# A change to a kernel

A Trainium2 kernel in Tile for eight cores. Each change is traced through the code before it is run; then its result is given, and at the end why.

## The inputs

From the reference program:

~~~python
kernel_name = 'mk_flamingo_gated_d1_seqx_r8_07eef5'
~~~

The reference program's inputs, by name, type and shape, before any split over the cores:

~~~text
x: bfloat16 [4, 256, 256]
ctx_512: bfloat16 [4, 1601, 64]
g_xattn: bfloat16 [1]
g_ffn: bfloat16 [1]
L0_xattn_Wq: bfloat16 [2048, 256]
L0_xattn_w_kc_q: bfloat16 [16, 128, 192]
L0_xattn_w_kc_kv: bfloat16 [16, 128, 64]
L0_xattn_W_qr: bfloat16 [16, 192, 64]
L0_xattn_W_kr: bfloat16 [16, 64, 64]
L0_xattn_Wo: bfloat16 [256, 2048]
L0_ffn_w1: bfloat16 [1024, 256]
L0_ffn_g1: bfloat16 [256]
L0_ffn_w2: bfloat16 [1024, 256]
L0_ffn_g2: bfloat16 [256]
L0_ffn_w3: bfloat16 [256, 1024]
L0_ffn_g3: bfloat16 [1024]
~~~

## The kernel

This version passes the check below.

~~~python
import math
import ml_dtypes
import numpy as np
import concourse.bass as bass
import concourse.tile as tile
from concourse import mybir
from concourse.masks import make_identity
F = mybir.dt.float32
B = mybir.dt.bfloat16
H16 = mybir.dt.float16
ACT = mybir.ActivationFunctionType
OP = mybir.AluOpType
X = mybir.AxisListType.X
ALL = ("core_a", "core_b", "hbm")
MAGIC = 1536.0
NT = 13
R = 124
L = 1601
C0 = 4
C1 = 9
def input_shard_spec():
    return {
        "x": (("core_a", "core_b"), "hbm", None),
        "ctx_512": (("core_a", "core_b"), None, None),
        "L0_xattn_Wq": (ALL, None),
        "L0_xattn_w_kc_q": (ALL, None, None),
        "L0_xattn_w_kc_kv": (ALL, None, None),
        "L0_xattn_W_qr": (ALL, None, None),
        "L0_xattn_W_kr": (ALL, None, None),
        "L0_xattn_Wo": (None, ALL),
        "L0_ffn_w1": (ALL, None),
        "L0_ffn_w2": (ALL, None),
        "L0_ffn_w3": (None, ALL),
    }
def _rows():
    p, t = np.meshgrid(np.arange(R), np.arange(NT), indexing="ij")
    return np.where(p < R - 1, NT * p + t, L - NT + t)
def _rope_table():
    inv = (1.0 / 10000.0 ** (np.arange(0, 64, 2, dtype=np.float32) / 64)).astype(np.float32)
    f = np.arange(L, dtype=np.float32)[:, None] * inv[None, :]
    sin = np.repeat(np.sin(f), 2, axis=-1)
    cos = np.repeat(np.cos(f), 2, axis=-1)
    sin[:, :32] = -sin[:, :32]
    tab = np.stack([cos, sin], axis=1)[_rows()]
    return np.ascontiguousarray(tab).astype(ml_dtypes.bfloat16)
def kernel(tc, ins, outs):
    nc = tc.nc
    groups = [list(range(8))]
    x_in = ins["x"][0, :, :]
    ctx_in = ins["ctx_512"][0, :, :]
    rope_d = nc.inline_tensor(_rope_table(), name="rope_c")
    with tc.sbuf_pool(name="sb", bufs=1) as sb, tc.sbuf_pool(name="pp", bufs=3) as ppool, tc.psum_pool(
        name="ps", bufs=1
    ) as ps:
        def s_tile(dtype=F):
            return ps.tile([128, 1024] if dtype == F else [128, 2048], dtype, tag="s", bufs=2, name="s")
        def b_tile(tag, dtype=F):
            return ps.tile([128, 512] if dtype == F else [128, 1024], dtype, tag=tag, name=tag)
        def flat(ap):
            names = "abcd"[: len(ap.shape) - 1]
            return ap.rearrange("p %s -> p (%s)" % (" ".join(names), " ".join(names)))
        order = tc.manual_schedule(
            engines={
                mybir.EngineType.PE,
                mybir.EngineType.DVE,
                mybir.EngineType.Activation,
                mybir.EngineType.Pool,
                mybir.EngineType.SP,
            }
        )
        order.__enter__()
        dz = sb.tile([128, 512], B, name="dz")
        nc.vector.memset(dz[:], 0.0)
        warm_t = [None]
        def warm_bank(tag):
            warm_t[0] = s_tile() if tag == "s" else b_tile(tag)
        def warm(n, cols, rhs=None):
            for _ in range(n):
                nc.tensor.matmul(
                    warm_t[0][:, 0:cols], dz[:, 0:128], dz[:, 0:cols] if rhs is None else rhs,
                    start=True, stop=True, skip_group_check=True,
                )
        warm_bank("avC")
        warm(5, 512)
        wq = sb.tile([128, 2, 256], B, name="wq")
        kcq = sb.tile([128, 2, 192], B, name="kcq")
        wqr = sb.tile([96, 2, 2, 64], B, name="wqr")
        wkr = sb.tile([128, 64], B, name="wkr")
        xt = sb.tile([128, 256], B, name="xt")
        kv = sb.tile([R, NT, 64], B, name="kv")
        rope = sb.tile([R, NT, 2, 64], B, name="rope")
        gx = sb.tile([128, 2], B, name="gx")
        g12 = sb.tile([128, 2, 256], B, name="g12")
        g3 = sb.tile([128, 1024], B, name="g3")
        kckv = sb.tile([128, 2, 64], B, name="kckv")
        wo = sb.tile([128, 2, 256], B, name="wo")
        wf = sb.tile([128, 3, 256], B, name="wf")
        ident = sb.tile([128, 128], B, name="ident")
        nc.sync.dma_start(out=wqr[:], in_=ins["L0_xattn_W_qr"][:, :, :].rearrange("h (p c) r -> p h c r", c=2))
        nc.scalar.dma_start(
            out=kcq[:],
            in_=ins["L0_xattn_w_kc_q"][:, :, :].rearrange("h k q -> (h k) q").rearrange("(p s) q -> p s q", s=2),
        )
        nc.gpsimd.dma_start(out=wkr[:], in_=ins["L0_xattn_W_kr"][:, :, :].rearrange("h d r -> (h d) r"))
        nc.sync.dma_start(out=wq[:], in_=ins["L0_xattn_Wq"][:, :].rearrange("(p s) d -> p s d", s=2))
        nc.scalar.dma_start(out=xt[:], in_=x_in)
        nc.gpsimd.dma_start(
            out=kv[R - 1 : R, :, :], in_=ctx_in[L - NT : L, :].rearrange("(p t) d -> p t d", p=1)
        )
        kv_src = ctx_in[0 : NT * (R - 1), :].rearrange("(p t) d -> p t d", t=NT)
        nc.sync.dma_start(out=kv[0 : R - 1, 0:C0, :], in_=kv_src[:, 0:C0, :])
        nc.scalar.preload_act_table_set("natural_log_exp_and_others")
        nc.sync.dma_start(out=rope[:, 0:C0], in_=rope_d[:, 0:C0, :, :])
        nc.sync.dma_start(out=kv[0 : R - 1, C0:NT, :], in_=kv_src[:, C0:NT, :])
        nc.sync.dma_start(out=rope[:, C0:NT], in_=rope_d[:, C0:NT, :, :])
        nc.sync.dma_start(out=wo[:], in_=ins["L0_xattn_Wo"][:, :].rearrange("(c p) k -> p c k", c=2))
        nc.sync.dma_start(out=kckv[:], in_=ins["L0_xattn_w_kc_kv"][:, :, :].rearrange("h k d -> k h d"))
        nc.sync.dma_start(out=wf[:, 0, :], in_=ins["L0_ffn_w1"][:, :])
        nc.sync.dma_start(out=wf[:, 1, :], in_=ins["L0_ffn_w2"][:, :])
        nc.sync.dma_start(
            out=wf[:, 2, :].rearrange("p (c k) -> p c k", c=2),
            in_=ins["L0_ffn_w3"][:, :].rearrange("(c p) k -> p c k", c=2),
        )
        nc.sync.dma_start(out=gx[:, 0:1], in_=ins["g_xattn"][:].partition_broadcast(128))
        nc.sync.dma_start(out=gx[:, 1:2], in_=ins["g_ffn"][:].partition_broadcast(128))
        for j, nm in enumerate(("L0_ffn_g1", "L0_ffn_g2")):
            nc.sync.dma_start(out=g12[:, j, :], in_=ins[nm][:].partition_broadcast(128))
        nc.sync.dma_start(out=g3[:], in_=ins["L0_ffn_g3"][:].partition_broadcast(128))
        make_identity(nc, ident[:])
        cst = sb.tile([128, 4], F, name="cst")
        for i, v in enumerate((1e-5, 1e-13, 0.5, -0.5)):
            nc.gpsimd.memset(cst[:, i : i + 1], v)
        magic = sb.tile([128, 1], F, name="magic")
        nc.gpsimd.memset(magic[:], MAGIC)
        lnk = sb.tile([128, 1], F, name="lnk")
        nc.gpsimd.memset(lnk[:], math.log(1.27e6))
        nmagic = sb.tile([128, 1], F, name="nmagic")
        nc.gpsimd.memset(nmagic[:], -MAGIC)
        kva = sb.tile([R, NT, 66], B, name="kva")
        nc.gpsimd.memset(kva[:, :, 64:66], 1.0)
        ones = sb.tile([128, 128], F, name="ones")
        nc.gpsimd.memset(ones[:], 1.0 / 262144.0)
        identh = sb.tile([128, 128], H16, name="identh")
        aown = sb.tile([128, 2, 128], B, name="aown")
        aev = sb.tile([128, 8, 2, 128], B, name="aev")
        bown = sb.tile([128, 1024], B, name="bown")
        bev = sb.tile([128, 8, 1024], B, name="bev")
        wabs = sb.tile([128, 3], F, name="wabs")
        sev = sb.tile([128, 8, 3], F, name="sev")
        wsend = sb.tile([128, 768], B, name="wsend")
        wev = sb.tile([128, 8, 768], B, name="wev")
        pid_v = nc.vector.partition_id()
        pid_g = nc.gpsimd.partition_id()
        coll = tc.collective(replica_groups=groups, shared_outs=[aev[:], sev[:], bev[:], wev[:]], sems=4)
        cc = coll.__enter__()
        sa, ss, sbb, sw = cc.sems
        st1 = sb.tile([128, 6], F, name="st1")
        mv1 = sb.tile([128, 2], F, name="mv1")
        rs1 = sb.tile([128, 2], F, name="rs1")
        xn = sb.tile([128, 256], B, name="xn")
        xnT = sb.tile([128, 2, 128], B, name="xnT")
        t1 = sb.tile([R, NT, 64], B, name="t1")
        t2 = sb.tile([R, NT, 64], B, name="t2")
        kvT = sb.tile([128, NT, 128], B, name="kvT")
        qT = sb.tile([128, 8, 128], B, name="qT")
        c1 = sb.tile([96, 2, 2, 256], B, name="c1")
        wT = sb.tile([128, 320], B, name="wT")
        m1 = sb.tile([96, 2, 128], B, name="m1")
        def rope_sin(t0, t1_):
            ts = slice(t0, t1_)
            nc.gpsimd.tensor_tensor(t2[:, ts, 0:32], kv[:, ts, 32:64], rope[:, ts, 1, 0:32], op=OP.mult)
            nc.gpsimd.tensor_tensor(t2[:, ts, 32:64], kv[:, ts, 0:32], rope[:, ts, 1, 32:64], op=OP.mult)
        def rope_cos(t0, t1_):
            ts = slice(t0, t1_)
            nc.vector.tensor_tensor(t1[:, ts, :], kv[:, ts, :], rope[:, ts, 0, :], op=OP.mult)
        def rope_add(t0, t1_):
            ts = slice(t0, t1_)
            nc.vector.tensor_tensor(kva[:, ts, 0:64], t1[:, ts, :], t2[:, ts, :], op=OP.add)
        def kvt_mm(t0, t1_, tag):
            kp = b_tile(tag, B)
            for t in range(t0, t1_):
                for j in range(2):
                    nc.tensor.transpose(
                        kp[64 * j : 64 * (j + 1), 128 * (t - t0) : 128 * (t - t0) + R], kva[:, t, 0:64], ident[0:R, 0:R]
                    )
            return kp[:, 0 : 128 * (t1_ - t0)].rearrange("p (t c) -> p t c", c=128)[:, :, 0:R]
        wtp0 = b_tile("m", B)
        for h in range(2):
            nc.tensor.transpose(
                wtp0[:, 128 + 96 * h : 128 + 96 * (h + 1)],
                wqr[:, h, :, :].rearrange("p c r -> p (c r)"),
                ident[0:96, 0:96],
            )
        nc.tensor.transpose(wtp0[0:64, 0:128], wkr[:], ident[:])
        nc.tensor.transpose(wtp0[64:128, 0:128], wkr[:], ident[:])
        nc.vector.tensor_copy(wT[:], wtp0[:, 0:320])
        c1p = [b_tile("avA"), b_tile("avB")]
        for c in range(2):
            for s in range(2):
                for h in range(2):
                    nc.tensor.matmul(
                        c1p[h][0:96, 256 * c : 256 * (c + 1)],
                        kcq[64 * h : 64 * (h + 1), s, c::2],
                        wq[64 * h : 64 * (h + 1), s, :],
                        start=(s == 0),
                        stop=(s == 1),
                    )
        m1p, m1q = s_tile(), s_tile()
        for h in range(2):
            for c, mp in ((0, m1p), (1, m1q)):
                nc.tensor.matmul(
                    mp[0:96, 64 * h : 64 * (h + 1)],
                    wT[64 * c : 64 * (c + 1), 128 + 96 * h : 128 + 96 * (h + 1)],
                    wT[64 * c : 64 * (c + 1), 64 * h : 64 * (h + 1)],
                    start=True,
                    stop=True,
                )
        nc.vector.bn_stats(st1[:], xt[:])
        nc.vector.bn_aggr(mv1[:], st1[:])
        nc.scalar.activation(rs1[:, 0:1], mv1[:, 1:2], ACT.Ln, bias=cst[:, 0:1])
        nc.vector.tensor_copy(flat(c1[:, 1]), c1p[1][0:96, :])
        nc.scalar.copy(flat(c1[:, 0]), c1p[0][0:96, :])
        nc.scalar.copy(m1[:, 1, :], m1q[0:96, 0:128])
        nc.vector.tensor_copy(m1[:, 0, :], m1p[0:96, 0:128])
        nc.scalar.activation(rs1[:, 1:2], rs1[:, 0:1], ACT.Exp, scale=-0.5)
        rope_sin(0, C0)
        rope_cos(0, C0)
        nc.vector.tensor_scalar(xn[:], xt[:], mv1[:, 0:1], rs1[:, 1:2], op0=OP.subtract, op1=OP.mult)
        rope_add(0, C0)
        warm(1, 256)
        ap_ = b_tile("avA")
        for h in range(2):
            for dc in range(2):
                for c in range(2):
                    nc.tensor.matmul(
                        ap_[:, 128 * dc + 64 * h : 128 * dc + 64 * (h + 1)],
                        c1[:, h, c, 128 * dc : 128 * (dc + 1)],
                        m1[:, c, 64 * h : 64 * (h + 1)],
                        start=(c == 0),
                        stop=(c == 1),
                    )
        xtp = b_tile("m", B)
        for c in range(2):
            nc.tensor.transpose(xtp[:, 128 * c : 128 * (c + 1)], xn[:, 128 * c : 128 * (c + 1)], ident[:])
        nc.scalar.copy(flat(xnT[:]), xtp[:, 0:256])
        nc.vector.tensor_copy(flat(aown[:]), ap_[:, 0:256])
        rope_cos(C0, C1)
        rope_sin(C0, C1)
        gt = sb.tile([128, 2], F, name="gt")
        gate = sb.tile([128, 2], F, name="gate")
        cc.remote_dma_broadcast_einops(
            aev[:].rearrange("p r c d -> p r (c d)"), flat(aown[:]), remote_sem=sa, repeat="R p f -> S p R f"
        )
        rope_sin(C1, NT)
        warm(2, 256)
        nc.scalar.copy(kvT[:, 0:C0, 0:R], kvt_mm(0, C0, "avB"))
        nc.gpsimd.tensor_scalar(gt[:], gx[:], 40.0, None, op0=OP.min)
        nc.scalar.activation(gt[:], gt[:], ACT.Exp, scale=2.0)
        nc.gpsimd.tensor_scalar(gt[:], gt[:], 1.0, None, op0=OP.add)
        qop = b_tile("m")
        for c in range(2):
            nc.tensor.matmul(qop[:, 0:128], aown[:, c, :], xnT[:, c, :], start=(c == 0), stop=(c == 1))
        rope_add(C0, C1)
        nc.vector.tensor_copy(qT[:, 0, :], qop[:, 0:128])
        kvt1 = kvt_mm(C0, C1, "avC")
        rope_cos(C1, NT)
        nc.gpsimd.tensor_copy(identh[:], ident[:])
        items = [(0, t) for t in range(NT)]
        items += [(j, t) for t in range(NT) for j in (1, 2)]
        items += [(j, t) for t in range(NT) for j in (3, 4)]
        items += [(j, t) for t in range(NT) for j in (5, 6)] + [(7, t) for t in range(NT)]
        units = [items[4 * u : 4 * u + 4] for u in range(len(items) // 4)]
        s_of, p_of = {}, {}
        ctxn = sb.tile([128, 16, 64], B, name="ctxn")
        rden = sb.tile([128, 16], F, name="rden")
        ctxT = sb.tile([128, 8, 128], B, name="ctxT")
        first_of_bank = set()
        banks = {}
        def scores(u):
            st = s_of[u] = s_tile()
            it = units[u]
            i = 0
            while i < 4:
                n = 1
                while i + n < 4 and it[i + n] == (it[i][0] + n, it[i][1]):
                    n += 1
                j, t = it[i]
                for par in range(2):
                    nc.tensor.matmul(
                        st[0:R, 512 * par + 128 * i : 512 * par + 128 * (i + n)],
                        kvT[64 * par : 64 * (par + 1), t, 0:R],
                        qT[64 * par : 64 * (par + 1), j : j + n, :],
                        start=True,
                        stop=True,
                    )
                i += n
        def exps(u):
            p = p_of[u] = ppool.tile([R, 2, 4, 128], B, name="p")
            nc.scalar.activation(flat(p[:]), s_of.pop(u)[0:R, :], ACT.Exp)
        def where(j):
            if j < 3:
                return "avA", 2 * j
            if j < 5:
                return "avB", 2 * (j - 3)
            return "avA2", 2 * (j - 5)
        def av(u):
            p = p_of.pop(u)
            for i, (j, t) in enumerate(units[u]):
                rows = R if t >= NT - 2 else R - 1
                key, o = where(j)
                fresh = key not in banks
                if fresh:
                    banks[key] = b_tile(key[0:3])
                for par in range(2):
                    nc.tensor.matmul(
                        banks[key][:, 65 * (o + par) : 65 * (o + par + 1)],
                        p[0:rows, par, i, :],
                        kva[0:rows, t, 0:65],
                        start=fresh and par == 0,
                        stop=t == NT - 1,
                        skip_group_check=True,
                    )
        def normalise(j0, n):
            key, o = where(j0)
            a3 = banks[key][:, 65 * o : 65 * (o + 2 * n)].rearrange("p (j d) -> p j d", d=65)
            hs = slice(2 * j0, 2 * (j0 + n))
            nc.vector.reciprocal(rden[:, hs].unsqueeze(2), a3[:, :, 64:65])
            nc.vector.tensor_tensor(
                ctxn[:, hs, :], a3[:, :, 0:64], rden[:, hs].unsqueeze(2).to_broadcast([128, 2 * n, 64]), op=OP.mult
            )
        def ctx_t(j0, n):
            cp = b_tile("m", B)
            for i in range(n):
                j = j0 + i
                nc.tensor.transpose(cp[:, 128 * i : 128 * (i + 1)], flat(ctxn[:, 2 * j : 2 * j + 2, :]), ident[:])
            nc.vector.tensor_copy(flat(ctxT[:, j0 : j0 + n, :]), cp[:, 0 : 128 * n])
        def b_of(j):
            return bown[:, :] if j == 0 else bev[:, j - 1, :]
        scores(0)
        warm_bank("avB")
        warm(3, 512)
        exps(0)
        nc.vector.tensor_copy(kvT[:, C0:C1, 0:R], kvt1)
        rope_add(C1, NT)
        scores(1)
        kvt2 = kvt_mm(C1, NT, "avB")
        cc.wait_inc(sa, 16, acquire=[aev[:]])
        nc.vector.tensor_copy(aev[:, bass.ds(pid_v, 1), :, :], aev[:, 7:8, :, :])
        nc.vector.tensor_copy(kvT[:, C1:NT, 0:R], kvt2)
        def q_of(tag, j0, n):
            qp = b_tile(tag)
            for i in range(n):
                for c in range(2):
                    nc.tensor.matmul(
                        qp[:, 128 * i : 128 * (i + 1)], aev[:, j0 - 1 + i, c, :], xnT[:, c, :], start=(c == 0), stop=(c == 1)
                    )
            nc.vector.tensor_copy(flat(qT[:, j0 : j0 + n, :]), qp[:, 0 : 128 * n])
        q_of("m", 1, 2)
        ath = sb.tile([128, 3], F, name="ath")
        woT = sb.tile([128, 2, 256], B, name="woT")
        b32 = sb.tile([128, 256], F, name="b32")
        bs = sb.tile([128, 1], F, name="bs")
        def out_weights_a():
            wop = b_tile("m", B)
            for h in range(2):
                for c in range(2):
                    nc.tensor.transpose(
                        wop[:, (2 * h + c) * 128 : (2 * h + c + 1) * 128], wo[:, c, 128 * h : 128 * (h + 1)], ident[:]
                    )
            nc.vector.tensor_copy(flat(woT[:]), wop[:, 0:512])
        def gates():
            nc.vector.reciprocal(gt[:], gt[:])
            nc.gpsimd.tensor_scalar(gate[:], gt[:], -2.0, 1.0, op0=OP.mult, op1=OP.add)
        def out_weights_b():
            bp = b_tile("m")
            for h in range(2):
                nc.tensor.matmul(bp[64 * h : 64 * (h + 1), 0:256], kckv[:, h, :], woT[:, h, :], start=True, stop=True)
            nc.vector.tensor_scalar(
                b32[:], bp[:, 0:256], gate[:, 0:1], None, op0=OP.mult, op1=OP.add, accum_out=bs[:]
            )
            nc.gpsimd.tensor_copy(bown[:, 768:1024], b32[:])
            nc.vector.tensor_scalar(bs[:], bs[:], 1.0 / 256.0, None, op0=OP.mult)
            for j in range(2):
                nc.vector.scalar_tensor_tensor(
                    bown[:, 256 * j : 256 * (j + 1)], b32[:], bs[:], g12[:, j, :], op0=OP.subtract, op1=OP.mult
                )
            nc.vector.tensor_scalar(bown[:, 512:768], b32[:], bs[:], None, op0=OP.subtract)
            cc.remote_dma_broadcast_einops(bev[:], bown[:], remote_sem=sbb, repeat="R p f -> S p R f")
        smean = sb.tile([128, 3], F, name="smean")
        def weight_means():
            for j in range(3):
                nc.vector.tensor_reduce(
                    wabs[:, j : j + 1], wf[:, j, :], axis=X, op=OP.add, apply_absolute_value=True
                )
            cc.remote_dma_broadcast_einops(sev[:], wabs[:], remote_sem=ss, repeat="R p f -> S p R f")
        def ternary():
            cc.wait_inc(ss, 16, acquire=[sev[:]])
            ssum = sb.tile([128, 3], F, name="ssum")
            nc.vector.tensor_reduce(ssum[:], sev[:].rearrange("p r j -> p j r"), axis=X, op=OP.add)
            sp = b_tile("m")
            nc.tensor.matmul(sp[:, 0:3], ones[:], ssum[:], start=True, stop=True)
            nc.vector.tensor_copy(smean[:], sp[:, 0:3])
        th = sb.tile([128, 2, 3], F, name="th")
        lt = sb.tile([128, 3, 256], B, name="lt")
        tern = sb.tile([128, 3, 256], B, name="tern")
        def ternary_b():
            k_th = math.atanh(0.5)
            nc.vector.tensor_scalar(th[:, 1, :], smean[:], 1e-8, -k_th, op0=OP.add, op1=OP.mult)
            nc.vector.tensor_scalar(th[:, 0, :], smean[:], 1e-8, k_th, op0=OP.add, op1=OP.mult)
            for j in range(3):
                nc.vector.tensor_scalar(lt[:, j, :], wf[:, j, :], th[:, 1, j : j + 1], None, op0=OP.is_lt)
                nc.vector.scalar_tensor_tensor(
                    tern[:, j, :], wf[:, j, :], th[:, 0, j : j + 1], lt[:, j, :], op0=OP.is_gt, op1=OP.subtract
                )
        def ternary_c():
            wtp = b_tile("m", B)
            for j in range(3):
                for c in range(2):
                    nc.tensor.transpose(
                        wtp[:, (2 * j + c) * 128 : (2 * j + c + 1) * 128], tern[:, j, 128 * c : 128 * (c + 1)], ident[:]
                    )
            nc.vector.tensor_copy(wsend[:], wtp[:, 0:768])
            cc.remote_dma_broadcast_einops(wev[:], wsend[:], remote_sem=sw, repeat="R p f -> S p R f")
        an = sb.tile([128, 3], F, name="an")
        ad = sb.tile([128, 3], F, name="ad")
        def dequant():
            nc.gpsimd.tensor_scalar(ad[:], smean[:], -1.0, 1.0, op0=OP.mult, op1=OP.add)
            nc.vector.reciprocal(ad[:], ad[:])
            nc.gpsimd.tensor_scalar(an[:], smean[:], 1.0, None, op0=OP.add)
            nc.gpsimd.tensor_tensor(an[:], an[:], ad[:], op=OP.mult)
        def dequant_b():
            nc.scalar.activation(ath[:], an[:], ACT.Ln)
            nc.gpsimd.tensor_scalar(ath[:], ath[:], 0.5, None, op0=OP.mult)
            nc.gpsimd.tensor_tensor(ath[:, 2:3], ath[:, 2:3], gate[:, 1:2], op=OP.mult)
        xhi = sb.tile([128, 4, 256], B, name="xhi")
        xlo = sb.tile([128, 3, 256], B, name="xlo")
        xf = sb.tile([128, 3, 256], F, name="xf")
        def residual():
            nc.vector.tensor_scalar(xf[:, 2, :], xt[:], mv1[:, 0:1], None, op0=OP.subtract)
            for j in range(2):
                nc.gpsimd.tensor_tensor(xf[:, j, :], xf[:, 2, :], g12[:, j, :], op=OP.mult)
            nc.gpsimd.tensor_copy(xhi[:, 0:3, :], xf[:])
            nc.gpsimd.tensor_copy(xhi[:, 3, :], xt[:])
        def residual_low():
            nc.gpsimd.tensor_tensor(xlo[:], xf[:], xhi[:, 0:3, :], op=OP.subtract)
        def o_start(part, o):
            if part == 2:
                nc.tensor.matmul(o[:, 256:512], ident[:], xhi[:, 3, :], start=False, stop=False, skip_group_check=True)
                return
            v = slice(0, 2) if part == 0 else slice(2, 3)
            n = 512 if part == 0 else 256
            nc.tensor.matmul(o[:, 0:n], ident[:], flat(xhi[:, v, :]), start=True, stop=False, skip_group_check=True)
        def o_low(part):
            v = slice(0, 2) if part == 0 else slice(2, 3)
            n = 512 if part == 0 else 256
            nc.tensor.matmul(
                o12[part][:, 0:n], ident[:], flat(xlo[:, v, :]), start=False, stop=False, skip_group_check=True
            )
        def o_add(part, o, j):
            a, b = ((0, 512), (512, 768), (768, 1024))[part]
            nc.tensor.matmul(
                o[:, 256:512] if part == 2 else o[:, 0 : b - a], ctxT[:, j, :], b_of(j)[:, a:b],
                start=False, stop=(j == 7), skip_group_check=True,
            )
        def b_arrived():
            cc.wait_inc(sbb, 16, acquire=[bev[:]])
            nc.gpsimd.tensor_copy(bev[:, bass.ds(nc.gpsimd.partition_id(), 1), :], bev[:, 7:8, :])
        o12 = [None, None]
        def begin_o(part, tag):
            o12[part] = b_tile(tag)
            o_start(part, o12[part])
        def add(*pj):
            return [lambda p=p, j=j: o_add(p, o12[p], j) for p, j in pj]
        todo = {
            0: [gates, residual, weight_means],
            1: [out_weights_a],
            3: [out_weights_b, residual_low],
            5: [lambda: q_of("avC", 3, 3)],
            6: [lambda: q_of("avB", 6, 2)],
            8: [ternary],
            9: [lambda: normalise(0, 3), ternary_b],
            11: [lambda: ctx_t(0, 3), b_arrived],
            12: [lambda: begin_o(0, "avC")],
            13: [lambda: o_low(0)],
            14: [ternary_c],
            15: add((0, 0)) + [dequant],
            16: add((0, 1)) + [lambda: normalise(3, 2)],
            17: add((0, 2)),
            18: [lambda: ctx_t(3, 2), lambda: begin_o(1, "avB")],
            19: add((0, 3)) + [dequant_b],
            20: add((0, 4)),
            21: [lambda: o_low(1)] + add((1, 0)),
            22: add((1, 1), (1, 2)) + [lambda: normalise(5, 2)],
            23: [lambda: ctx_t(5, 2)] + add((1, 3), (1, 4)),
            24: add((0, 5), (0, 6), (1, 5), (1, 6)),
        }
        nu = len(units)
        for u in range(nu):
            if u + 1 < nu:
                exps(u + 1)
            if u + 2 < nu:
                scores(u + 2)
            if u < nu - 1:
                av(u)
            for f in todo.get(u, ()):
                f()
        av(nu - 1)
        warm_bank("s")
        normalise(7, 1)
        warm(2, 512)
        ctx_t(7, 1)
        o_add(1, o12[1], 7)
        o_add(0, o12[0], 7)
        cc.wait_inc(sw, 16, acquire=[wev[:]])
        coll.__exit__(None, None, None)
        o1, o2 = o12
        sqj = sb.tile([128, 256], B, name="sqj")
        vs = sb.tile([128, 4], F, name="vs")
        nc.scalar.activation(sqj[:], o2[:, 0:256], ACT.Square, accum_out=vs[:, 0:1])
        nc.scalar.activation(vs[:, 1:2], vs[:, 0:1], ACT.Ln, scale=(1.0 + 1e-8) / 256.0, bias=cst[:, 1:2])
        nc.scalar.activation(vs[:, 2:3], vs[:, 1:2], ACT.Exp, scale=-0.5, bias=lnk[:])
        am = sb.tile([128, 2], F, name="am")
        ra = sb.tile([128, 2], F, name="ra")
        sc = sb.tile([128, 2], F, name="sc")
        rr = sb.tile([128, 2], F, name="rr")
        for j in range(2):
            nc.vector.tensor_reduce(
                am[:, j : j + 1], o1[:, 256 * j : 256 * (j + 1)], axis=X, op=OP.max, apply_absolute_value=True
            )
        for j in range(2):
            nc.vector.reciprocal(ra[:, j : j + 1], am[:, j : j + 1])
        for j in range(2):
            nc.vector.tensor_scalar(sc[:, j : j + 1], ra[:, j : j + 1], 127.0, vs[:, 2:3], op0=OP.mult, op1=OP.min)
        o_start(2, o2)
        for j in range(8):
            o_add(2, o2, j)
        nc.scalar.preload_act_table_set("silu_and_others")
        qh = sb.tile([128, 2, 256], H16, name="qh")
        qqT = sb.tile([128, 4, 128], B, name="qqT")
        nc.vector.tensor_scalar(qh[:, 0, :], o1[:, 0:256], sc[:, 0:1], MAGIC, op0=OP.mult, op1=OP.add)
        nc.vector.tensor_scalar(qh[:, 1, :], o1[:, 256:512], sc[:, 1:2], MAGIC, op0=OP.mult, op1=OP.add)
        warm(1, 256)
        for j, tag in ((0, "m"), (1, "avA")):
            qtp = b_tile(tag, H16)
            for c in range(2):
                nc.tensor.transpose(
                    qtp[:, c * 128 : (c + 1) * 128], qh[:, j, 128 * c : 128 * (c + 1)], identh[:]
                )
            if j == 0:
                nc.vector.tensor_scalar(flat(qqT[:, 0:2, :]), qtp[:, 0:256], MAGIC, None, op0=OP.subtract)
                warm(1, 256)
            else:
                nc.vector.tensor_scalar(flat(qqT[:, 2:4, :]), qtp[:, 0:256], MAGIC, None, op0=OP.subtract)
        nc.vector.reciprocal(rr[:], sc[:])
        nc.vector.tensor_scalar(rr[:], rr[:], vs[:, 2:3], 1.0 / 1.27e6, op0=OP.mult, op1=OP.mult)
        nc.vector.tensor_tensor(rr[:], rr[:], ath[:, 0:2], op=OP.mult)
        uu = {}
        for j, n in ((0, 0), (0, 1), (1, 0), (1, 1)):
            u_ = uu[j, n] = s_tile() if n == 0 else b_tile("avA" if j == 0 else "avC")
            for c in range(2):
                nc.tensor.matmul(
                    u_[:, 0:512],
                    qqT[:, 2 * j + c, :],
                    wev[:, 4 * n : 4 * n + 4, (2 * j + c) * 128 : (2 * j + c + 1) * 128],
                    start=(c == 0),
                    stop=(c == 1),
                )
        sl = [sb.tile([128, 512], B, name="sl%d" % n) for n in range(2)]
        hh = [sb.tile([128, 512], B, name="hh%d" % n) for n in range(2)]
        hga = sb.tile([128, 2, 512], B, name="hga")
        hg = [hga[:, 0, :], hga[:, 1, :]]
        sq = sb.tile([128, 512], B, name="sq")
        ssq = sb.tile([128, 2], F, name="ssq")
        tm = sb.tile([128, 2], F, name="tm")
        x1 = sb.tile([128, 256], F, name="x1")
        nc.vector.tensor_copy(x1[:], o2[:, 256:512])
        for n in range(2):
            nc.scalar.activation(sl[n][:], uu[0, n][:, 0:512], ACT.Silu, scale=rr[:, 0:1])
            nc.vector.scalar_tensor_tensor(hh[n][:], uu[1, n][:, 0:512], rr[:, 1:2], sl[n][:], op0=OP.mult, op1=OP.mult)
        for n in range(2):
            nc.scalar.activation(sq[:], hh[n][:], ACT.Square, scale=1.0 / (32.0 * 1.27e6), accum_out=ssq[:, n : n + 1])
            nc.vector.tensor_tensor(hg[n], hh[n][:], g3[:, 512 * n : 512 * (n + 1)], op=OP.mult)
        nc.vector.tensor_reduce(tm[:, 0:1], flat(hga[:]), axis=X, op=OP.max, apply_absolute_value=True)
        warm_bank("s")
        warm(3, 512, hh[0][:])
        warm(3, 512, hh[1][:])
        warm(3, 512, hg[1])
        base = sb.tile([128, 1], F, name="base")
        lim = sb.tile([128, 1], F, name="lim")
        t3 = sb.tile([128, 2], F, name="t3")
        sc3 = sb.tile([128, 1], F, name="sc3")
        r3 = sb.tile([128, 2], F, name="r3")
        nc.gpsimd.tensor_scalar(base[:], ssq[:, 0:1], 1e-8 / 1.27e6**2, None, op0=OP.add)
        nc.gpsimd.tensor_tensor(base[:], base[:], ssq[:, 1:2], op=OP.add)
        nc.gpsimd.tensor_tensor(lim[:], base[:], cst[:, 3:4], op=OP.pow)
        nc.vector.reciprocal(t3[:, 1:2], tm[:, 0:1])
        nc.vector.tensor_scalar(sc3[:], t3[:, 1:2], 127.0, lim[:], op0=OP.mult, op1=OP.min)
        hq = [sb.tile([128, 256], H16, name="hq%d" % n) for n in range(4)]
        hT = [sb.tile([128, 2, 128], B, name="hT%d" % n) for n in range(4)]
        for n in (0, 1, 3, 2):
            src = hg[n // 2][:, 256 * (n % 2) : 256 * (n % 2 + 1)]
            if n == 2:
                nc.scalar.activation(hq[n][:], src, ACT.Identity, scale=sc3[:], bias=magic[:])
            else:
                nc.vector.tensor_scalar(hq[n][:], src, sc3[:], MAGIC, op0=OP.mult, op1=OP.add)
        yp = b_tile("avB")
        hps = {}
        for n, tag in ((0, "m"), (1, "avA"), (3, "avC"), (2, "s")):
            hp = hps[n] = s_tile(H16) if tag == "s" else b_tile(tag, H16)
            for r in range(2):
                nc.tensor.transpose(hp[:, 128 * r : 128 * (r + 1)], hq[n][:, 128 * r : 128 * (r + 1)], identh[:])
            if n == 2:
                nc.scalar.activation(flat(hT[n][:]), hp[:, 0:256], ACT.Identity, bias=nmagic[:])
            else:
                nc.vector.tensor_scalar(flat(hT[n][:]), hp[:, 0:256], MAGIC, None, op0=OP.subtract)
        for k, n in enumerate((0, 1, 3, 2)):
            for r in range(2):
                nc.tensor.matmul(
                    yp[:, 0:256], hT[n][:, r, :], wev[:, 2 * n + r, 512:768], start=(k + r == 0), stop=(k + r == 4)
                )
        nc.vector.reciprocal(r3[:, 0:1], sc3[:])
        nc.vector.tensor_scalar(r3[:, 0:1], r3[:, 0:1], lim[:], 1.0 / 1.27e6, op0=OP.mult, op1=OP.mult)
        nc.vector.tensor_tensor(r3[:, 0:1], r3[:, 0:1], ath[:, 2:3], op=OP.mult)
        y = sb.tile([128, 256], B, name="y")
        nc.vector.scalar_tensor_tensor(y[:], yp[:, 0:256], r3[:, 0:1], x1[:], op0=OP.mult, op1=OP.add)
        yev = sb.tile([128, 8, 256], B, name="yev")
        with tc.collective(replica_groups=groups, shared_outs=[yev[:]], sems=1) as cc2:
            (sy,) = cc2.sems
            cc2.remote_dma_broadcast_einops(yev[:], y[:], remote_sem=sy, repeat="R p f -> S p R f")
            cc2.wait_inc(sy, 16, acquire=[yev[:]])
        out = outs[0][:, :, :].rearrange("b s d -> (b s) d").rearrange("(r p) d -> p r d", r=8)
        nc.sync.dma_start(out=out, in_=yev[:])
        order.__exit__(None, None, None)
~~~

## The check

Each version is built for the chip and then run in the instruction-level simulator with its race detector on. The run must end, and the outputs must be finite and agree with the reference within bounds. A version can fail by a data race, a semaphore race, a deadlock, NaN or inf, wrong values, a read of memory that it has not written, or a refusal by the build. The simulator fills memory that was never written with NaN and refuses most reads of bytes that still belong to an earlier tile. Tile gives a tile its slot at its first write; tiles of one tag take their slots in the order in which the code first writes them, while other ready work may be reordered; a deadlock over slots is found when the kernel is built.

## Change 1, to the kernel above

~~~diff
--- before.py
+++ after.py
@@ -140,6 +140,8 @@
         nc.gpsimd.memset(kva[:, :, 64:66], 1.0)
         ones = sb.tile([128, 128], F, name="ones")
         nc.gpsimd.memset(ones[:], 1.0 / 262144.0)
+        onec = sb.tile([128, 1], B, name="onec")
+        nc.gpsimd.memset(onec[:], 1.0)
         identh = sb.tile([128, 128], H16, name="identh")
         aown = sb.tile([128, 2, 128], B, name="aown")
         aev = sb.tile([128, 8, 2, 128], B, name="aev")
@@ -507,6 +509,10 @@
         av(nu - 1)
         warm_bank("s")
         normalise(7, 1)
+        oks = sb.tile([128, 2, 16], B, name="oks")
+        nc.gpsimd.tensor_scalar(oks[:, 0, :], rden[:], 1e-30, None, op0=OP.is_ge)
+        nc.gpsimd.tensor_scalar(oks[:, 1, :], rden[:], 1e15, None, op0=OP.is_le)
+        nc.gpsimd.tensor_tensor(oks[:, 0, :], oks[:, 0, :], oks[:, 1, :], op=OP.mult)
         warm(2, 512)
         ctx_t(7, 1)
         o_add(1, o12[1], 7)
@@ -514,115 +520,181 @@
         cc.wait_inc(sw, 16, acquire=[wev[:]])
         coll.__exit__(None, None, None)
         o1, o2 = o12
-        sqj = sb.tile([128, 256], B, name="sqj")
-        vs = sb.tile([128, 4], F, name="vs")
-        nc.scalar.activation(sqj[:], o2[:, 0:256], ACT.Square, accum_out=vs[:, 0:1])
-        nc.scalar.activation(vs[:, 1:2], vs[:, 0:1], ACT.Ln, scale=(1.0 + 1e-8) / 256.0, bias=cst[:, 1:2])
-        nc.scalar.activation(vs[:, 2:3], vs[:, 1:2], ACT.Exp, scale=-0.5, bias=lnk[:])
-        am = sb.tile([128, 2], F, name="am")
-        ra = sb.tile([128, 2], F, name="ra")
-        sc = sb.tile([128, 2], F, name="sc")
-        rr = sb.tile([128, 2], F, name="rr")
-        for j in range(2):
-            nc.vector.tensor_reduce(
-                am[:, j : j + 1], o1[:, 256 * j : 256 * (j + 1)], axis=X, op=OP.max, apply_absolute_value=True
-            )
-        for j in range(2):
-            nc.vector.reciprocal(ra[:, j : j + 1], am[:, j : j + 1])
-        for j in range(2):
-            nc.vector.tensor_scalar(sc[:, j : j + 1], ra[:, j : j + 1], 127.0, vs[:, 2:3], op0=OP.mult, op1=OP.min)
-        o_start(2, o2)
-        for j in range(8):
-            o_add(2, o2, j)
-        nc.scalar.preload_act_table_set("silu_and_others")
-        qh = sb.tile([128, 2, 256], H16, name="qh")
-        qqT = sb.tile([128, 4, 128], B, name="qqT")
-        nc.vector.tensor_scalar(qh[:, 0, :], o1[:, 0:256], sc[:, 0:1], MAGIC, op0=OP.mult, op1=OP.add)
-        nc.vector.tensor_scalar(qh[:, 1, :], o1[:, 256:512], sc[:, 1:2], MAGIC, op0=OP.mult, op1=OP.add)
-        warm(1, 256)
-        for j, tag in ((0, "m"), (1, "avA")):
-            qtp = b_tile(tag, H16)
-            for c in range(2):
-                nc.tensor.transpose(
-                    qtp[:, c * 128 : (c + 1) * 128], qh[:, j, 128 * c : 128 * (c + 1)], identh[:]
+        y = sb.tile([128, 256], B, name="y")
+        okn = sb.tile([1, 1], F, name="okn")
+        flag = sb.tile([1, 1], mybir.dt.int32, name="flag")
+        okb = [None]
+        def count():
+            okb[0] = b_tile("avA")
+            nc.tensor.matmul(okb[0][0:1, 0:16], onec[:], oks[:, 0, :], start=True, stop=True)
+        def judge():
+            nc.vector.tensor_reduce(okn[:], okb[0][0:1, 0:16], axis=X, op=OP.min)
+            nc.vector.tensor_scalar(flag[:], okn[:], 127.5, None, op0=OP.is_gt)
+        def ffn(o1, o2, fast):
+            sqj = sb.tile([128, 256], B, name="sqj")
+            vs = sb.tile([128, 4], F, name="vs")
+            nc.scalar.activation(sqj[:], o2[:, 0:256], ACT.Square, accum_out=vs[:, 0:1])
+            nc.scalar.activation(vs[:, 1:2], vs[:, 0:1], ACT.Ln, scale=(1.0 + 1e-8) / 256.0, bias=cst[:, 1:2])
+            nc.scalar.activation(vs[:, 2:3], vs[:, 1:2], ACT.Exp, scale=-0.5, bias=lnk[:])
+            am = sb.tile([128, 2], F, name="am")
+            ra = sb.tile([128, 2], F, name="ra")
+            sc = sb.tile([128, 2], F, name="sc")
+            rr = sb.tile([128, 2], F, name="rr")
+            for j in range(2):
+                nc.vector.tensor_reduce(
+                    am[:, j : j + 1], o1[:, 256 * j : 256 * (j + 1)], axis=X, op=OP.max, apply_absolute_value=True
                 )
-            if j == 0:
-                nc.vector.tensor_scalar(flat(qqT[:, 0:2, :]), qtp[:, 0:256], MAGIC, None, op0=OP.subtract)
+            for j in range(2):
+                nc.vector.reciprocal(ra[:, j : j + 1], am[:, j : j + 1])
+            for j in range(2):
+                nc.vector.tensor_scalar(sc[:, j : j + 1], ra[:, j : j + 1], 127.0, vs[:, 2:3], op0=OP.mult, op1=OP.min)
+            o_start(2, o2)
+            for j in range(8):
+                o_add(2, o2, j)
+            if fast:
+                count()
+            if fast:
+                nc.scalar.preload_act_table_set("silu_and_others")
+            qh = sb.tile([128, 2, 256], H16, name="qh")
+            qqT = sb.tile([128, 4, 128], B, name="qqT")
+            nc.vector.tensor_scalar(qh[:, 0, :], o1[:, 0:256], sc[:, 0:1], MAGIC, op0=OP.mult, op1=OP.add)
+            nc.vector.tensor_scalar(qh[:, 1, :], o1[:, 256:512], sc[:, 1:2], MAGIC, op0=OP.mult, op1=OP.add)
+            if fast:
                 warm(1, 256)
-            else:
-                nc.vector.tensor_scalar(flat(qqT[:, 2:4, :]), qtp[:, 0:256], MAGIC, None, op0=OP.subtract)
-        nc.vector.reciprocal(rr[:], sc[:])
-        nc.vector.tensor_scalar(rr[:], rr[:], vs[:, 2:3], 1.0 / 1.27e6, op0=OP.mult, op1=OP.mult)
-        nc.vector.tensor_tensor(rr[:], rr[:], ath[:, 0:2], op=OP.mult)
-        uu = {}
-        for j, n in ((0, 0), (0, 1), (1, 0), (1, 1)):
-            u_ = uu[j, n] = s_tile() if n == 0 else b_tile("avA" if j == 0 else "avC")
-            for c in range(2):
-                nc.tensor.matmul(
-                    u_[:, 0:512],
-                    qqT[:, 2 * j + c, :],
-                    wev[:, 4 * n : 4 * n + 4, (2 * j + c) * 128 : (2 * j + c + 1) * 128],
-                    start=(c == 0),
-                    stop=(c == 1),
-                )
-        sl = [sb.tile([128, 512], B, name="sl%d" % n) for n in range(2)]
-        hh = [sb.tile([128, 512], B, name="hh%d" % n) for n in range(2)]
-        hga = sb.tile([128, 2, 512], B, name="hga")
-        hg = [hga[:, 0, :], hga[:, 1, :]]
-        sq = sb.tile([128, 512], B, name="sq")
-        ssq = sb.tile([128, 2], F, name="ssq")
-        tm = sb.tile([128, 2], F, name="tm")
-        x1 = sb.tile([128, 256], F, name="x1")
-        nc.vector.tensor_copy(x1[:], o2[:, 256:512])
-        for n in range(2):
-            nc.scalar.activation(sl[n][:], uu[0, n][:, 0:512], ACT.Silu, scale=rr[:, 0:1])
-            nc.vector.scalar_tensor_tensor(hh[n][:], uu[1, n][:, 0:512], rr[:, 1:2], sl[n][:], op0=OP.mult, op1=OP.mult)
-        for n in range(2):
-            nc.scalar.activation(sq[:], hh[n][:], ACT.Square, scale=1.0 / (32.0 * 1.27e6), accum_out=ssq[:, n : n + 1])
-            nc.vector.tensor_tensor(hg[n], hh[n][:], g3[:, 512 * n : 512 * (n + 1)], op=OP.mult)
-        nc.vector.tensor_reduce(tm[:, 0:1], flat(hga[:]), axis=X, op=OP.max, apply_absolute_value=True)
-        warm_bank("s")
-        warm(3, 512, hh[0][:])
-        warm(3, 512, hh[1][:])
-        warm(3, 512, hg[1])
-        base = sb.tile([128, 1], F, name="base")
-        lim = sb.tile([128, 1], F, name="lim")
-        t3 = sb.tile([128, 2], F, name="t3")
-        sc3 = sb.tile([128, 1], F, name="sc3")
-        r3 = sb.tile([128, 2], F, name="r3")
-        nc.gpsimd.tensor_scalar(base[:], ssq[:, 0:1], 1e-8 / 1.27e6**2, None, op0=OP.add)
-        nc.gpsimd.tensor_tensor(base[:], base[:], ssq[:, 1:2], op=OP.add)
-        nc.gpsimd.tensor_tensor(lim[:], base[:], cst[:, 3:4], op=OP.pow)
-        nc.vector.reciprocal(t3[:, 1:2], tm[:, 0:1])
-        nc.vector.tensor_scalar(sc3[:], t3[:, 1:2], 127.0, lim[:], op0=OP.mult, op1=OP.min)
-        hq = [sb.tile([128, 256], H16, name="hq%d" % n) for n in range(4)]
-        hT = [sb.tile([128, 2, 128], B, name="hT%d" % n) for n in range(4)]
-        for n in (0, 1, 3, 2):
-            src = hg[n // 2][:, 256 * (n % 2) : 256 * (n % 2 + 1)]
-            if n == 2:
-                nc.scalar.activation(hq[n][:], src, ACT.Identity, scale=sc3[:], bias=magic[:])
-            else:
-                nc.vector.tensor_scalar(hq[n][:], src, sc3[:], MAGIC, op0=OP.mult, op1=OP.add)
-        yp = b_tile("avB")
-        hps = {}
-        for n, tag in ((0, "m"), (1, "avA"), (3, "avC"), (2, "s")):
-            hp = hps[n] = s_tile(H16) if tag == "s" else b_tile(tag, H16)
-            for r in range(2):
-                nc.tensor.transpose(hp[:, 128 * r : 128 * (r + 1)], hq[n][:, 128 * r : 128 * (r + 1)], identh[:])
-            if n == 2:
-                nc.scalar.activation(flat(hT[n][:]), hp[:, 0:256], ACT.Identity, bias=nmagic[:])
-            else:
-                nc.vector.tensor_scalar(flat(hT[n][:]), hp[:, 0:256], MAGIC, None, op0=OP.subtract)
-        for k, n in enumerate((0, 1, 3, 2)):
-            for r in range(2):
-                nc.tensor.matmul(
-                    yp[:, 0:256], hT[n][:, r, :], wev[:, 2 * n + r, 512:768], start=(k + r == 0), stop=(k + r == 4)
-                )
-        nc.vector.reciprocal(r3[:, 0:1], sc3[:])
-        nc.vector.tensor_scalar(r3[:, 0:1], r3[:, 0:1], lim[:], 1.0 / 1.27e6, op0=OP.mult, op1=OP.mult)
-        nc.vector.tensor_tensor(r3[:, 0:1], r3[:, 0:1], ath[:, 2:3], op=OP.mult)
-        y = sb.tile([128, 256], B, name="y")
-        nc.vector.scalar_tensor_tensor(y[:], yp[:, 0:256], r3[:, 0:1], x1[:], op0=OP.mult, op1=OP.add)
+            for j, tag in ((0, "m"), (1, "avA")):
+                qtp = b_tile(tag, H16)
+                for c in range(2):
+                    nc.tensor.transpose(
+                        qtp[:, c * 128 : (c + 1) * 128], qh[:, j, 128 * c : 128 * (c + 1)], identh[:]
+                    )
+                if j == 0:
+                    nc.vector.tensor_scalar(flat(qqT[:, 0:2, :]), qtp[:, 0:256], MAGIC, None, op0=OP.subtract)
+                    if fast:
+                        warm(1, 256)
+                else:
+                    nc.vector.tensor_scalar(flat(qqT[:, 2:4, :]), qtp[:, 0:256], MAGIC, None, op0=OP.subtract)
+            nc.vector.reciprocal(rr[:], sc[:])
+            nc.vector.tensor_scalar(rr[:], rr[:], vs[:, 2:3], 1.0 / 1.27e6, op0=OP.mult, op1=OP.mult)
+            nc.vector.tensor_tensor(rr[:], rr[:], ath[:, 0:2], op=OP.mult)
+            uu = {}
+            for j, n in ((0, 0), (0, 1), (1, 0), (1, 1)):
+                u_ = uu[j, n] = s_tile() if n == 0 else b_tile("avA" if j == 0 else "avC")
+                for c in range(2):
+                    nc.tensor.matmul(
+                        u_[:, 0:512],
+                        qqT[:, 2 * j + c, :],
+                        wev[:, 4 * n : 4 * n + 4, (2 * j + c) * 128 : (2 * j + c + 1) * 128],
+                        start=(c == 0),
+                        stop=(c == 1),
+                    )
+            sl = [sb.tile([128, 512], B, name="sl%d" % n) for n in range(2)]
+            hh = [sb.tile([128, 512], B, name="hh%d" % n) for n in range(2)]
+            hga = sb.tile([128, 2, 512], B, name="hga")
+            hg = [hga[:, 0, :], hga[:, 1, :]]
+            sq = sb.tile([128, 512], B, name="sq")
+            ssq = sb.tile([128, 2], F, name="ssq")
+            tm = sb.tile([128, 2], F, name="tm")
+            x1 = sb.tile([128, 256], F, name="x1")
+            if fast:
+                judge()
+            nc.vector.tensor_copy(x1[:], o2[:, 256:512])
+            for n in range(2):
+                nc.scalar.activation(sl[n][:], uu[0, n][:, 0:512], ACT.Silu, scale=rr[:, 0:1])
+                nc.vector.scalar_tensor_tensor(hh[n][:], uu[1, n][:, 0:512], rr[:, 1:2], sl[n][:], op0=OP.mult, op1=OP.mult)
+            for n in range(2):
+                nc.scalar.activation(sq[:], hh[n][:], ACT.Square, scale=1.0 / (32.0 * 1.27e6), accum_out=ssq[:, n : n + 1])
+                nc.vector.tensor_tensor(hg[n], hh[n][:], g3[:, 512 * n : 512 * (n + 1)], op=OP.mult)
+            nc.vector.tensor_reduce(tm[:, 0:1], flat(hga[:]), axis=X, op=OP.max, apply_absolute_value=True)
+            if fast:
+                warm_bank("s")
+            if fast:
+                warm(3, 512, hh[0][:])
+            if fast:
+                warm(3, 512, hh[1][:])
+            if fast:
+                warm(3, 512, hg[1])
+            base = sb.tile([128, 1], F, name="base")
+            lim = sb.tile([128, 1], F, name="lim")
+            t3 = sb.tile([128, 2], F, name="t3")
+            sc3 = sb.tile([128, 1], F, name="sc3")
+            r3 = sb.tile([128, 2], F, name="r3")
+            nc.gpsimd.tensor_scalar(base[:], ssq[:, 0:1], 1e-8 / 1.27e6**2, None, op0=OP.add)
+            nc.gpsimd.tensor_tensor(base[:], base[:], ssq[:, 1:2], op=OP.add)
+            nc.gpsimd.tensor_tensor(lim[:], base[:], cst[:, 3:4], op=OP.pow)
+            nc.vector.reciprocal(t3[:, 1:2], tm[:, 0:1])
+            nc.vector.tensor_scalar(sc3[:], t3[:, 1:2], 127.0, lim[:], op0=OP.mult, op1=OP.min)
+            hq = [sb.tile([128, 256], H16, name="hq%d" % n) for n in range(4)]
+            hT = [sb.tile([128, 2, 128], B, name="hT%d" % n) for n in range(4)]
+            for n in (0, 1, 3, 2):
+                src = hg[n // 2][:, 256 * (n % 2) : 256 * (n % 2 + 1)]
+                if n == 2:
+                    nc.scalar.activation(hq[n][:], src, ACT.Identity, scale=sc3[:], bias=magic[:])
+                else:
+                    nc.vector.tensor_scalar(hq[n][:], src, sc3[:], MAGIC, op0=OP.mult, op1=OP.add)
+            yp = b_tile("avB")
+            hps = {}
+            for n, tag in ((0, "m"), (1, "avA"), (3, "avC"), (2, "s")):
+                hp = hps[n] = s_tile(H16) if tag == "s" else b_tile(tag, H16)
+                for r in range(2):
+                    nc.tensor.transpose(hp[:, 128 * r : 128 * (r + 1)], hq[n][:, 128 * r : 128 * (r + 1)], identh[:])
+                if n == 2:
+                    nc.scalar.activation(flat(hT[n][:]), hp[:, 0:256], ACT.Identity, bias=nmagic[:])
+                else:
+                    nc.vector.tensor_scalar(flat(hT[n][:]), hp[:, 0:256], MAGIC, None, op0=OP.subtract)
+            for k, n in enumerate((0, 1, 3, 2)):
+                for r in range(2):
+                    nc.tensor.matmul(
+                        yp[:, 0:256], hT[n][:, r, :], wev[:, 2 * n + r, 512:768], start=(k + r == 0), stop=(k + r == 4)
+                    )
+            nc.vector.reciprocal(r3[:, 0:1], sc3[:])
+            nc.vector.tensor_scalar(r3[:, 0:1], r3[:, 0:1], lim[:], 1.0 / 1.27e6, op0=OP.mult, op1=OP.mult)
+            nc.vector.tensor_tensor(r3[:, 0:1], r3[:, 0:1], ath[:, 2:3], op=OP.mult)
+            nc.vector.scalar_tensor_tensor(y[:], yp[:, 0:256], r3[:, 0:1], x1[:], op0=OP.mult, op1=OP.add)
+        ffn(o12[0], o12[1], True)
+        def guarded():
+            for hd in range(16):
+                j, par = hd // 2, hd % 2
+                half = slice(64 * par, 64 * (par + 1))
+                st = [s_tile(), s_tile()]
+                mx = sb.tile([128, 5], F, name="mx")
+                chunks = [(0, 4), (4, 4), (8, 4), (12, 1)]
+                view = []
+                for k, (t0, n) in enumerate(chunks):
+                    v = st[k // 2][:, 512 * (k % 2) : 512 * (k % 2) + R * n]
+                    view.append(v)
+                    nc.tensor.matmul(v, qT[half, j, :], kvT[half, t0 : t0 + n, 0:R], start=True, stop=True)
+                for k in range(4):
+                    nc.vector.tensor_reduce(mx[:, k : k + 1], view[k], axis=X, op=OP.max)
+                nc.vector.tensor_reduce(mx[:, 4:5], mx[:, 0:4], axis=X, op=OP.max)
+                nc.vector.tensor_scalar(mx[:, 4:5], mx[:, 4:5], -1.0, None, op0=OP.mult)
+                pb = sb.tile([128, NT, R], B, name="pb")
+                for k, (t0, n) in enumerate(chunks):
+                    nc.scalar.activation(flat(pb[:, t0 : t0 + n, :]), view[k], ACT.Exp, bias=mx[:, 4:5])
+                pT = sb.tile([R, NT, 128], B, name="pT")
+                for t0, n, tag in ((0, 8, "m"), (8, 5, "avC")):
+                    tp = b_tile(tag, B)
+                    for i in range(n):
+                        nc.tensor.transpose(tp[0:R, 128 * i : 128 * (i + 1)], pb[:, t0 + i, :], ident[:])
+                    nc.vector.tensor_copy(flat(pT[:, t0 : t0 + n, :]), tp[0:R, 0 : 128 * n])
+                acc = b_tile("avA")
+                for t in range(NT):
+                    rows = R if t >= NT - 2 else R - 1
+                    nc.tensor.matmul(
+                        acc[:, 0:65], pT[0:rows, t, :], kva[0:rows, t, 0:65], start=(t == 0), stop=(t == NT - 1)
+                    )
+                nc.vector.reciprocal(rden[:, hd : hd + 1], acc[:, 64:65])
+                nc.vector.tensor_scalar(ctxn[:, hd, :], acc[:, 0:64], rden[:, hd : hd + 1], None, op0=OP.mult)
+            ctx_t(0, 4)
+            ctx_t(4, 4)
+            for p, tag in ((0, "avC"), (1, "avB")):
+                begin_o(p, tag)
+                o_low(p)
+                for j in range(8):
+                    o_add(p, o12[p], j)
+            ffn(o12[0], o12[1], False)
+        bad = nc.values_load(flag[0:1, 0:1])
+        with tc.If(bad == 1):
+            guarded()
         yev = sb.tile([128, 8, 256], B, name="yev")
         with tc.collective(replica_groups=groups, shared_outs=[yev[:]], sems=1) as cc2:
             (sy,) = cc2.sems
~~~

### Trace

1. The hunks, in order.
 - Hunk 1: `onec`, [128,1] bf16 in SBUF, set to 1.0 by Pool.
 - Hunk 2: `oks`, [128,2,16] bf16; three Pool operations on `rden` after `normalise(7, 1)`.
 - Hunk 3a: `y`, `okn` [1,1] fp32, `flag` [1,1] int32. `count()` takes a PSUM tile of tag "avA" (one bank, bufs=1) and writes columns 0:16 of partition 0. `judge()` reads it on the vector engine.
 - Hunk 3b: the tail becomes `ffn(o1, o2, fast)`, with `count()` after the part-2 `o_add` loop and `judge()` before the `x1` copy.
 - Hunk 3c: `guarded()` recomputes attention per head, then calls `ffn` again; `nc.values_load` and `tc.If(bad == 1)` choose it.

2. `onec` and `oks`. `nc.gpsimd.memset(onec[:], 1.0)` writes all 128 rows early. `oks[:, 0, :]` and `oks[:, 1, :]` are each written by a Pool comparison of `rden`, then multiplied. `rden` has 16 columns; `normalise` is called with (0,3), (3,2), (5,2), (7,1), covering columns 0:6, 6:10, 10:14, 14:16. All 16 are written before the read. All operands are in SBUF, so the Pool ban on PSUM is not touched. Closed by the `normalise(7, 1)` just above.

3. `count()` operands: lhsT `onec` [128,1], rhs `oks[:, 0, :]` [128,16], output [1,16] fp32 in one bank, both operands bf16. Each column sums 128 zeros or ones, so a healthy run gives 128.0, and `is_gt` 127.5 gives `flag` = 1. The shapes and memories are legal.

4. The sense of the flag. `bad = nc.values_load(flag[0:1, 0:1])` is 1 when every denominator is in range, so `tc.If(bad == 1)` enters `guarded()` on healthy data. Does that spoil values? Only if `guarded()` is wrong, since it overwrites `y` with a recomputation of the same quantity. The name is reversed, yet the result need not be. Step 8 takes up the branch itself.

5. Slots of tag "avA" in the first `ffn`. `b_tile` calls `ps.tile(..., tag=tag)` in a pool with `bufs=1`, so "avA" has one slot. The attention bank `avA2` is last read by `normalise(7, 1)`. First writes of the tag from there, in code order:
 - (i) `okb[0]`, by the matmul in `count()`;
 - (ii) `qtp` for j=1, from `for j, tag in ((0, "m"), (1, "avA"))`;
 - (iii) `uu[0, 1]`, from `b_tile("avA" if j == 0 else "avC")`;
 - (iv) `hps[1]`.
 Tile (ii) can take the slot only after every access to (i) is done. The accesses to (i) are the count matmul and `nc.vector.tensor_reduce(okn[:], okb[0][0:1, 0:16], ...)` in `judge()`. Where does that reduce stand relative to the users of (ii)?

6. The vector-engine order. The kernel enters `tc.manual_schedule` with PE, DVE, Activation, Pool and SP all listed, and leaves it only at the last line, so these engines carry their instructions in the written order. In the fast `ffn` the DVE order after the scales is: `qh[:, 0, :]`, `qh[:, 1, :]`, `qqT[:, 0:2, :]` from the "m" `qtp`, `qqT[:, 2:4, :]` from the "avA" `qtp`, three `rr` operations, then `judge()`'s reduce, then the `x1` copy.
 The PE order is: part-2 `o_add` for j = 0..7, count matmul, `warm(1, 256)`, two transposes into "m", `warm(1, 256)`, two transposes into "avA", then the `uu` matmuls.
 The dependences close as follows:
 - the transposes into "avA" wait for the release of `okb[0]`;
 - that release waits for `judge()`'s `tensor_reduce`;
 - that reduce stands behind the DVE write of `qqT[:, 2:4, :]`;
 - that write reads the "avA" `qtp`, hence waits for those same transposes.
 This is a cycle of four edges.

7. Can the cycle be opened? Could `qtp` use another slot? The tag has `bufs=1`, and the four single-bank tags plus two two-bank "s" buffers already take 4 + 4 = 8 banks. Could the reduce run early? Its data need only the count matmul, so a free scheduler could lift it; but `mybir.EngineType.DVE` is in the manual set, so it keeps its place after `qqT[:, 2:4, :]`. Could the order of first writes swap (i) and (ii)? Both are PE writes, and tiles of one tag are first written in code order. A second blocked claim follows: (iii) `uu[0, 1]` on the PE also precedes `judge()`, though it alone would not cycle. Before the change the slot was free at this point: its last reader was `normalise(7, 1)`, long before on the DVE. The cycle stands and depends on no data value.

8. The remaining places, briefly. In `guarded()`, the chunks (0,4), (4,4), (8,4), (12,1) give 496, 496, 496 and 124 fp32 columns, each inside a 512-column bank at offset 0 or 512. The reduces cover exactly those columns. `pb` is filled over all 13 tiles before the transposes; "m" takes 8·128 = 1024 bf16 columns, the whole tile, and "avC" takes 640. `pT[0:rows]` uses 123 rows for t below 11 and 124 after, the row rule of `av`. The reversed maximum enters as `bias`, and normalisation removes it. `acc` on "avA" is read by the reciprocal and the scale before the next head's `acc` is written. No fault is visible there.

9. The second `ffn` skips `count()` and `judge()` through `fast` being False, so its "avA" sequence is `qtp`, `uu[0, 1]`, `hps[1]`, each read on the DVE before the next is written. Its repeated SBUF names reuse slots whose readers are all earlier. The cycle belongs to the fast call only. How `tc.If` behaves inside a manual schedule cannot be settled from the printed lines, but the fast call lies before it.

10. Weighing. The reversed condition changes which path supplies `y`, but on healthy data no wrong value follows from it. The certain fault is the slot wait: `okb[0]` holds the only "avA" slot until `judge()`, while the DVE must first consume a `qtp` that needs that slot. It holds on every schedule that keeps the written DVE order, and a slot cycle is found when the kernel is built, before any value is computed. The forecast is a deadlock.

Verdict before the run: it deadlocks (chance of passing: 6 in 100).

### Result

The version deadlocked.

~~~text
concourse.bass_interp.DeadlockException: Deadlock detected!
Tile avA_955 (needed by I-956, InstMatmult from kernel.py::567) is waiting for a slot of tag 'avA' (without tag= or offset=, a tile's tag is its name) of pool 'ps' (bufs=1); all of that tag's slots are held by avA_942.
If the tiles on a line above must be live at the same time, raise bufs= for their tag or give some of them another tag.
Core 0, ins I-957, InstMatmult from kernel.py::567 deadlocked waiting for instruction I-956, InstMatmult from kernel.py::567 to start in instruction I-957
Core 0, ins I-958, InstTensorScalarPtr from kernel.py::575 deadlocked waiting for instruction I-956, InstMatmult from kernel.py::567 to complete in instruction I-958
Core 0, ins I-958, InstTensorScalarPtr from kernel.py::575 deadlocked waiting for instruction I-957, InstMatmult from kernel.py::567 to complete in instruction I-958
Core 0, ins I-959, InstReciprocal from kernel.py::576 deadlocked waiting for instruction I-958, InstTensorScalarPtr from kernel.py::575 to start in instruction I-959
Core 0, ins I-960, InstTensorScalarPtr from kernel.py::577 deadlocked waiting for instruction I-959, InstReciprocal from kernel.py::576 to complete in instruction I-960
Core 0, ins I-961, InstTensorTensor from kernel.py::578 deadlocked waiting for instruction I-960, InstTensorScalarPtr from kernel.py::577 to complete in instruction I-961
Core 0, ins I-963, InstMatmult from kernel.py::583 deadlocked waiting for instruction I-957, InstMatmult from kernel.py::567 to start in instruction I-963
Core 0, ins I-964, InstMatmult from kernel.py::583 deadlocked waiting for instruction I-963, InstMatmult from kernel.py::583 to start in instruction I-964
Core 0, ins I-966, InstMatmult from kernel.py::583 deadlocked waiting for instruction I-964, InstMatmult from kernel.py::583 to start in instruction I-966
Core 0, ins I-966, InstMatmult from kernel.py::583 deadlocked waiting for instruction I-956,
~~~

## Trying a fix

Steps 5 to 7 found this fault. `avA_942` is `okb[0]`; `avA_955` is the second `qtp`, whose transposes are I-956 and I-957, and I-958 is the `qqT[:, 2:4, :]` write. A repair must put the reduce of `judge()` before that write, so it goes directly behind `count()`.

~~~diff
--- before.py
+++ after.py
@@ -554,4 +554,5 @@
             if fast:
                 count()
+                judge()
             if fast:
                 nc.scalar.preload_act_table_set("silu_and_others")
@@ -596,6 +597,4 @@
             tm = sb.tile([128, 2], F, name="tm")
             x1 = sb.tile([128, 256], F, name="x1")
-            if fast:
-                judge()
             nc.vector.tensor_copy(x1[:], o2[:, 256:512])
             for n in range(2):
~~~

The reduce now precedes both `qh` writes and needs only the count matmul, which waits for `oks` and for earlier matmuls, none of which needs a later vector operation. The "avA" slot is therefore free before `qtp`. No tile is added. The risk left is what the deadlock hid: `nc.values_load` and `tc.If` inside the manual schedule, and `guarded()`, which healthy data enters because `flag` is 1. Its slots and arithmetic recount correctly, so passing is somewhat likelier than not. Chance of passing: 66 in 100.

The patched version passed the check.

The run confirms that the patched version builds and meets the check; it was not run on a chip. It does not show which way `tc.If(bad == 1)` went. The patch cures the fault; both `qh` writes now stand behind a reduce that waits for the part-2 matmuls. The sentence above that a repair must put the reduce before the `qqT[:, 2:4, :]` write is too strict: with `count()` and `judge()` both written after the last read of `hps[1]`, no later "avA" tile of the fast call would wait for `okb[0]`, and the cycle would be gone as well. The condition `bad == 1`, true on healthy denominators, remains to be mended.

## Why change 1 failed

The deciding rule is that a single slot is freed only after the last access to its tile, while the listed engines keep their written order. It comes from the kernel's `bufs=1` and `tc.manual_schedule` and from the message.

Before the change nothing took tag "avA" between the attention bank read by `normalise(7, 1)` and the second `qtp`, so the slot was free whenever those transposes came up.

On a chip. The build stops while the instructions are being ordered, so no program exists and nothing reaches a chip.

The trace in hindsight. Step 6 decided it, with step 5's slot list. One clause of step 9 is false: it says that each of `qtp`, `uu[0, 1]` and `hps[1]` is read on the DVE, but `uu[0, 1]` is read on the scalar engine, by the Silu `nc.scalar.activation`; the cycle does not turn on it. Recounted: 4 + 4 = 8 banks, chunks of 496, 496, 496 and 124 columns, and `rden` columns 0:6, 6:10, 10:14, 14:16 all hold. The result settles the doubt of step 7 whether the reduce could be lifted: it was not. Step 9 left `tc.If` inside a manual schedule open; the patched version keeps that branch and builds. The reversed `bad == 1` of step 4 also stays in the patched version, whose values met the check.

To carry over. When a new tile borrows a single-slot tag in a manually ordered kernel, check that its last reader is written, on its engine, ahead of any instruction that depends on the tag's next tile.
